# A change to a kernel

A Trainium2 kernel in raw Bass. Each change is traced through the code before it is run; then its result is given, and at the end why.

## The inputs

From the reference program:

~~~python
kernel_name = 'mk_adaln_d1_jaxref_r8_43ea11'
~~~

The reference program's inputs, by name, type and shape:

~~~text
L0_attn_x: float32 [4, 512, 256]
L0_attn_wq: float32 [256, 256]
L0_attn_wk: float32 [256, 64]
L0_attn_wv: float32 [256, 64]
L0_attn_wo: float32 [256, 256]
L0_ffn_gate_w: float32 [16, 256]
L0_ffn_expert_up_w: float32 [16, 352, 256]
L0_ffn_expert_down_w: float32 [16, 256, 176]
L0_ffn_shared_up_w: float32 [704, 256]
L0_ffn_shared_down_w: float32 [256, 352]
L0_c: float32 [4, 256]
L0_wmod: float32 [256, 1536]
~~~

## The kernel

This version passes the check below. Parts that the changes do not touch are left out, as marked.

~~~python
from contextlib import ExitStack
import numpy as np
import concourse.bass as bass
from concourse import mybir
P = 128
ALU = mybir.AluOpType
ACT = mybir.ActivationFunctionType
AX = mybir.AxisListType
F32 = mybir.dt.float32
I32 = mybir.dt.int32
U32 = mybir.dt.uint32
BF16 = mybir.dt.bfloat16
B, T, D = 4, 512, 256
NH, NKV, HD = 32, 8, 8
REP = NH // NKV
DC = D // P
QT = T // P
NT = B * QT
GH = NKV // 2
HH = NH // 2
E, I = 16, 176
G, TOPG, TOPK = 4, 2, 4
I1 = I - P
SCHUNKS = (P, P, 2 * I - 2 * P)
PARTS = 3
PR = PARTS * PARTS * HD
KR = PR + PARTS
EPS = 1e-5
NEG = -1e30
REGION = B * T + P
TILES = B * T * TOPK // P + E - 1
XT, YO = 8, 4
I2 = I // 2
ROW = D + 1 + E
DUMMY = E * REGION
ARENA = 40609
SCALE = float(HD) ** -0.5
SA, CA, GA, SB, CB, GB = (DC * n for n in range(6))
HALVES = 2 * B
GROUPS = [(q, kt) for q in range(QT) for kt in (q, *range(q))]
NG = len(GROUPS)
E_TOT = NG * GH
FIRST = {q: GROUPS.index((q, q)) for q in range(QT)}
S_HEADS = {0: 4, 1: 2, 2: 1, 3: 1}
S_PAIRS = {q: HH // (2 * S_HEADS[q]) for q in range(QT)}
S_BASE = {q: sum(S_PAIRS[k] for k in range(q)) for q in range(QT)}
S_TOT = sum(S_PAIRS.values())
WEIGH = {n: (1, n + 8) if n < 2 else (0, n - 2) for n in range(NG)}
LEAVE = {1: (1, 3), 2: (0, 0), 4: (0, 1), 7: (0, 2)}
SLOTS = 4
QBUF = 3
def adaln_block(nc, x, wq, wk, wv, wo, gate_t, up_t, down_t, shared_up_t, shared_down_t, c_t, wmod, out):
    q_parts = nc.dram_tensor("q_parts", (B, 2, PARTS, HD, HH * T), BF16, kind="Internal").ap()
    k_parts = nc.dram_tensor("k_parts", (B, PARTS, 2, HD, GH * T), BF16, kind="Internal").ap()
    mod_rows = nc.dram_tensor("mod_rows", (B, 4 * D), F32, kind="Internal").ap()
    x_rows = nc.dram_tensor("x_rows", (DUMMY + P, ROW), F32, kind="Internal").ap()
    y_sum = [nc.dram_tensor(f"y_sum{i}", (B * T + P, D), F32, kind="Internal").ap() for i in range(2)]
    y_values = nc.dram_tensor("y_values", (2, GH, REP, HD, T), F32, kind="Internal").ap()
    y_totals = nc.dram_tensor("y_totals", (2, GH * REP, T), F32, kind="Internal").ap()
    y_inverse = nc.dram_tensor("y_inverse", (2, GH * REP, T), F32, kind="Internal").ap()
    with ExitStack() as ctx:
        def sb(name, shape, dt=F32):
            return ctx.enter_context(nc.sbuf_tensor(name, shape, dt))
        def sem(name):
            return ctx.enter_context(nc.semaphore(name))
        bank = ctx.enter_context(nc.psum_tensor("bank", [P, 8, 512], F32))
# ... lines 67 to 74 left out
        X = sb("X", [P, NT, D])
# ... lines 76 to 85 left out
            def take(*dims, dt=F32):
                n = int(np.prod(dims))
                words = n // 2 if dt == BF16 else n
                piece = arena[:, place[0]:place[0] + words]
                place[0] += words
                assert place[0] <= arena.shape[1]
                if dt != F32:
                    piece = piece.bitcast(dt)
                names = "abcd"[:len(dims)]
                return piece.rearrange(f"p ({' '.join(names)}) -> p {' '.join(names)}", **dict(zip(names, dims)))
# ... lines 96 to 98 left out
        Q = [take(HH, T, dt=BF16) for i in range(QBUF)]
        K = [take(GH, T, dt=BF16) for i in (2, 0, 1)]
        K = [K[1], K[2], K[0]]
# ... lines 102 to 106 left out
        V_AT, O_AT = 30369, 34465
        take = region(V_AT)
        V = take(NT, NKV, 32)
        O = [take(REP, T) for s in range(2)]
        Yp = [take(T) for k in range(2)]
        Y = [take(T) for s in range(2)]
# ... lines 113 to 163 left out
        slots = sb("slots", [P, NT, TOPK], U32)
        few = sb("few", [P, 8, E])
        big = sb("big", [P, QT, TOPK, E])
        totals = big.rearrange("p a b c -> p (a b c)")[:, 0:64]
# ... lines 168 to 192 left out
        def credit():
            given[0] += 1
            return credits[:, given[0]:given[0] + 1]
        chained = [0]
        def link(eng, ins):
            chained[0] += 1
            ins.then_inc(s["chain"], 1)
            eng.wait_ge(s["chain"], chained[0])
        def above(eng, signal, count):
            if count > 0:
                eng.wait_ge(signal, count)
        def layer_norm(dve, b, to):
# ... lines 205 to 215 left out
            for i in range(QT):
                last = nc.vector.tensor_scalar(to(i), X[:, b * QT + i, :], ln_mv[:, i, 0:1], ln_rs[:, i:i + 1],
                                               ALU.subtract, ALU.mult)
            last.then_inc(s["xn_ready"], 1)
        MISC, OBANK = 7, 6
# ... lines 221 to 231 left out
        def pairs_after(q, slot):
            n = (q + 1) * GH
            return range(slot * S_PAIRS[q] // n, (slot + 1) * S_PAIRS[q] // n)
        def turn_banks(b):
            return ((0, 1), 2) if b == 0 else ((3, 4), 5) if b == 1 else ((7, 6), 7)
        def norm_start(dve, b0, b1):
# ... lines 238 to 245 left out
            for t in range(b0 * QT, b1 * QT):
                last = nc.vector.scalar_tensor_tensor(out=rows[:, t, 0:D], in0=X[:, t, :], scalar=norm_mv[:, t, 0:1],
                                                      in1=gate_bc[:, t // QT, 3, :], op0=ALU.subtract, op1=ALU.mult)
            last.then_inc(s["centred"], 1)
        def deviation2(act, b0, b1):
            act.wait_ge(s["norm_mv"], 1 + (b0 > 0))
            nc.scalar.activation(norm_sd[:, b0 * QT:b1 * QT], norm_mv[:, b0 * QT:b1 * QT, 1], ACT.Sqrt,
                                 bias=eps[:, :]).then_inc(s["ln_sdev"], 1)
        def norm_end(dve, b0, b1):
            dve.wait_ge(s["ln_sdev"], B + 1 + (b0 > 0))
            nc.vector.reciprocal(norm_rs[:, b0 * QT:b1 * QT], norm_sd[:, b0 * QT:b1 * QT]).then_inc(s["inverse_sd"], 1)
            dve.wait_ge(s["centred"], 1 + (b0 > 0))
            dve.wait_ge(s["inverse_sd"], 1 + (b0 > 0))
            for t in range(b0 * QT, b1 * QT):
                last = nc.vector.scalar_tensor_tensor(out=rows[:, t, 0:D], in0=rows[:, t, 0:D],
                                                      scalar=norm_rs[:, t:t + 1], in1=gate_bc[:, t // QT, 2, :],
                                                      op0=ALU.mult, op1=ALU.add)
                if t % QT == QT - 1:
                    last.then_inc(s["norm2"], 1)
        PLACE = {}
# ... lines 266 to 274 left out
        with nc.Block() as block:
            @block.sync
            def _(sp):
                def load_x(b):
                    sp.dma_start(X[:, b * QT:b * QT + QT, :], x[b].rearrange("(t p) d -> p t d", p=P)).then_inc(x_in[b], 16)
                def store_parts(b):
                    i = b % 2
                    sp.wait_ge(s["low_done"], b + 1)
                    sp.dma_start(q_parts[b].rearrange("h j d (n t) -> (d n) (h j) t", n=HH),
                                 parts[i][:, 0:2, :, :].rearrange("p h j t -> p (h j) t")).then_inc(q_out[i], 16)
                    sp.dma_start(k_parts[b].rearrange("j h d (g t) -> (h d g) j t", g=GH),
                                 parts[i][0:64, 2, :, :]).then_inc(q_out[i], 16)
                def load_half(u):
                    b, h, i = u // 2, u % 2, u % QBUF
                    for n in range(PARTS):
                        rows_ = slice(PARTS * HD * n, PARTS * HD * n + PARTS * HD)
                        sp.dma_start(Q[i][rows_, :, :].rearrange("p n t -> p (n t)"),
                                     q_parts[b, h].rearrange("j d m -> (j d) m")).then_inc(q_in[i], 16)
                        sp.dma_start(K[i][rows_, :, :].rearrange("p g t -> p (g t)"),
                                     k_parts[b, n, h].unsqueeze(0).to_broadcast([PARTS, HD, GH * T])).then_inc(k_in[i], 16)
                def put_negm(u, q):
                    n = QT * u + q
                    sp.wait_ge(s["nm_split"], 4 * n + 4)
                    for j in range(PARTS):
                        sp.dma_start(Q[u % QBUF][PR + j:PR + j + 1, :, q * P:q * P + P],
                                     nm_parts[q % 2][:, j, :]).then_inc(nm_in[q % 2], 16)
                def send_values(u):
                    h = u % 2
                    sp.wait_ge(s["o_free"], QT * u + QT)
                    above(sp, y_in[h], 32 * (u // 2))
                    for g in range(GH):
                        sp.dma_start(y_values[h, g].rearrange("r d t -> d r t"),
                                     O[h][32 * g:32 * g + HD, :, :]).then_inc(y_out[h], 16)
                        sp.dma_start(y_totals[h, g * REP:g * REP + REP, :].unsqueeze(0),
                                     O[h][32 * g + HD:32 * g + HD + 1, :, :]).then_inc(y_out[h], 16)
                def fetch_values(u):
                    h = u % 2
                    sp.wait_ge(y_out[h], 128 * (u // 2 + 1))
                    above(sp, s["y_ready"], u)
                    if u % 2 == 0:
                        above(sp, s["x2_ready"], u)
                    sp.dma_start(totals, y_totals[h].rearrange("n (a t) -> (n a) t", a=P // (GH * REP))).then_inc(t_in[h], 16)
                    sp.dma_start(Yp[0][:, :], y_values[h].rearrange("g r d t -> (g r d) t")).then_inc(y_in[h], 16)
                def spread_inverse(u):
                    h = u % 2
                    sp.wait_ge(s["inverted"], u + 1)
                    sp.dma_start(y_inverse[h].rearrange("n (a t) -> (n a) t", a=P // (GH * REP)), inverse
                                 ).then_inc(i_out[h], 16)
                    sp.wait_ge(i_out[h], 16 * (u // 2 + 1))
                    sp.dma_start(Yp[1][:, :], y_inverse[h].unsqueeze(1).to_broadcast([GH * REP, HD, T])).then_inc(y_in[h], 16)
# ... lines 325 to 400 left out
                def load(t):
                    row = sp.value_load(tile_row[0:1, t:t + 1], min_val=0, max_val=DUMMY)
                    sp.dma_start(xt[t % XT], x_rows[bass.ds(row, P), :]).then_inc(xt_in[t % XT], 16)
# ... lines 404 to 422 left out
            def _(pe):
                def turn_x(b):
                    pe.wait_ge(s["xn_ready"], b + 1)
                    above(pe, s["h_ready"], DC * b)
                    for c in range(DC):
                        for i in range(QT):
                            last = nc.tensor.transpose(bank[:, c, i * P:i * P + P], xn[:, i, c * P:c * P + P], ident[:, :])
                    last.then_inc(s["tr_done"], 1)
# ... lines 431 to 454 left out
                def gate_rows():
                    pe.wait_ge(s["wg_in"], 16)
                    for k in range(2):
                        for c in range(DC):
                            last = nc.tensor.matmul(bank[0:B, 6 + k, :], sc_sb[:, c, :],
                                                    wmod_sb[:, c, GA * P + 512 * k:GA * P + 512 * k + 512],
                                                    start=(c == 0), stop=(c == DC - 1))
                    last.then_inc(s["gate_mm"], 1)
# ... lines 463 to 481 left out
                def scores(u, n, g):
                    k, (q, kt) = u % QBUF, GROUPS[n]
                    if kt == q and g == 0:
                        pe.wait_ge(nm_in[q % 2], 48 * ((QT * u + q) // 2 + 1))
                    tile = E_TOT * u + GH * n + g
                    above(pe, s["st_free"], tile - 1)
                    nc.tensor.matmul(bank[:, 4 + tile % 2, :], K[k][0:KR, g, kt * P:kt * P + P],
                                     Q[k][0:KR, g * REP:g * REP + REP, q * P:q * P + P], start=True, stop=True,
                                     skip_group_check=True).then_inc(s["st_ready"], 1)
                def weigh_values(u, n):
                    b, h, (q, kt) = u // 2, u % 2, GROUPS[n]
                    pe.wait_ge(s["st_free"], E_TOT * u + GH * n + GH)
                    if kt == q:
                        pe.wait_ge(s["p_ready"], GH * (QT * u + q) + GH)
                        above(pe, s["o_free"], QT * u + q)
                    for g in range(GH):
                        last = nc.tensor.matmul(bank[32 * g:32 * g + 32, OBANK, :], V[:, b * QT + kt, h * GH + g, :],
                                                probs[:, (NG * u + n) % SLOTS, g, :], start=(kt == q),
                                                stop=(kt == max(q - 1, 0)), skip_group_check=True)
                    last.then_inc(s["av_done"], 1)
                def turn_max(u, q):
                    use = misc_use["turn", u, q]
                    pe.wait_ge(s["s_free"], S_TOT * u + S_BASE[q] + S_PAIRS[q])
                    above(pe, s["misc_free"], use)
                    nc.tensor.transpose(bank[0:HH, MISC, 0:P], negm[u % 2][:, q, :], ident[:, :]).then_inc(s["misc_ready"], 1)
                def project(b, w):
                    use = misc_use["project", b, w]
                    pe.wait_ge(s["y_ready"], 2 * b + 2)
                    above(pe, s["misc_free"], use)
                    for i in range(2):
                        t = (2 * w + i) * P
                        for h in range(2):
                            last = nc.tensor.matmul(bank[:, MISC, i * D:i * D + D], Y[h][:, t:t + P], wo_sb[:, h, :],
                                                    start=(h == 0 and i == 0), stop=(h == 1), skip_group_check=True)
                    last.then_inc(s["misc_ready"], 1)
# ... lines 517 to 566 left out
                def turn(b):
                    (k0, k1), _ = turn_banks(b)
                    pe.wait_ge(s["norm2"], b + 1)
                    if b == B - 1:
                        pe.wait_ge(s["ys_ready"], 2)
                    for c, k in enumerate((k0, k1)):
                        for i in range(QT):
                            last = nc.tensor.transpose(bank[:, k, i * P:i * P + P],
                                                       rows[:, b * QT + i, c * P:c * P + P], ident[:, :])
                    last.then_inc(s["tr_done"], 1)
# ... lines 577 to 582 left out
                def logits(b):
                    _, k2 = turn_banks(b)
                    pe.wait_ge(s["h_ready"], DC * (B + b) + DC)
                    for i in range(QT):
                        for c in range(DC):
                            t = b * T + i * P
                            last = nc.tensor.matmul(bank[:, k2, i * E:i * E + E], h2T[:, c, t:t + P], gate_sb[:, c, :],
                                                    start=(i == 0 and c == 0), stop=(c == DC - 1),
                                                    skip_group_check=True)
                    last.then_inc(s["lg_done"], 1)
                def shared_up(n, k):
                    v = 3 * n + k
                    if n > 0:
                        pe.wait_ge(s["sh_a"], v - 2)
                    w = SCHUNKS[k]
                    for i in range(2):
                        c0 = i * 2 * I + k * P
                        for c in range(DC):
                            last = nc.tensor.matmul(bank[0:w, 2 * k + i, :], ws_up[:, c, c0:c0 + w],
                                                    h2T[:, c, n * T:n * T + T], start=(c == 0), stop=(c == DC - 1))
                    last.then_inc(s["sh_up"], 1)
# ... lines 604 to 635 left out
                def project_last(w):
                    if w == 0:
                        pe.wait_ge(s["y_ready"], HALVES)
                    else:
                        pe.wait_ge(s["pos_used"], 1)
                    for i in range(2):
                        t = (2 * w + i) * P
                        for h in range(2):
                            last = nc.tensor.matmul(bank[:, 7 - w, i * D:i * D + D], Y[h][:, t:t + P], wo_sb[:, h, :],
                                                    start=(h == 0 and i == 0), stop=(h == 1), skip_group_check=True)
                    last.then_inc(s["y_mm"], 1)
# ... lines 647 to 678 left out
                def turn_rows(t):
                    pe.wait_ge(xt_in[t % XT], 16 * (t // XT) + 16)
                    above(pe, s["xT_ready"], t - 1)
                    for c in range(DC):
                        last = nc.tensor.transpose(bank[:, t % 2, c * P:c * P + P],
                                                   xt[t % XT][:, c * P:c * P + P], ident[:, :])
                    last.then_inc(s["tx_done"], 1)
                def expert_of(t):
                    return pe.value_load(tile_expert[0:1, t:t + 1], min_val=0, max_val=E - 1)
                def up(t, e):
                    w = w_up.rearrange("p e c n -> p (e c n)")
                    pe.wait_ge(s["xT_ready"], t + 1)
                    above(pe, s["a_ready"], t - 1)
                    for c in range(DC):
                        last = nc.tensor.matmul(bank[:, 2 + t % 2, 0:2 * I], xT[t % 2][:, c, :],
                                                w[:, bass.ds(e * (DC * 2 * I) + c * 2 * I, 2 * I)],
                                                start=(c == 0), stop=(c == DC - 1))
                    last.then_inc(s["up_done"], 1)
                def turn_act(t):
                    pe.wait_ge(s["a_ready"], t + 1)
                    above(pe, s["aT_ready"], t - 1)
                    for c in range(2):
                        last = nc.tensor.transpose(bank[0:I2, 4 + t % 2, c * P:c * P + P],
                                                   act_g[t % 2][:, c * I2:c * I2 + I2], ident[:, :])
                    last.then_inc(s["ta_done"], 1)
                def down(t, e):
                    pe.wait_ge(s["aT_ready"], t + 1)
                    above(pe, s["yo_ready"], t - 1)
                    for c in range(2):
                        w = w_down[c].rearrange("p e n -> p (e n)")
                        last = nc.tensor.matmul(bank[:, 6 + t % 2, 0:D], actT[t % 2][0:I2, c, :],
                                                w[0:I2, bass.ds(e * D, D)], start=(c == 0), stop=(c == 1))
                    last.then_inc(s["dn_done"], 1)
# ... lines 712 to 730 left out
                def deviation(b):
                    act.wait_ge(s["ln_stats"], b + 1)
                    nc.scalar.activation(ln_sd[:, :], ln_mv[:, :, 1], ACT.Sqrt,
                                         bias=eps[:, :]).then_inc(s["ln_sdev"], 1)
                def modulate(b):
                    act.wait_ge(s["tr_done"], b + 1)
                    above(act, s["qkv_done"], 3 * (b - 1))
                    for c in range(DC):
                        nc.scalar.activation(hT[b % 2][:, c, :], bank[:, c, :], ACT.Identity,
                                             bias=mod[:, SA + c, b:b + 1],
                                             scale=mod[:, CA + c, b:b + 1]).then_inc(s["h_ready"], 1)
# ... lines 742 to 771 left out
                def out_of_psum(u, q):
                    h = u % 2
                    cum = NG * u + FIRST[q] + q + 1
                    act.wait_ge(s["av_done"], cum)
                    if q == 0:
                        above(act, y_out[h], 128 * (u // 2))
                    if (u, q) == (0, 0):
                        act.wait_ge(s["counted"], 1)
                        act.wait_ge(s["gate_out"], 16)
                    nc.scalar.activation(O[h][:, :, q * P:q * P + P],
                                         bank[:, OBANK, :].rearrange("p (r t) -> p r t", r=REP),
                                         ACT.Copy).then_inc(s["o_free"], 1)
# ... lines 784 to 804 left out
                def out_of_psum_turned(b):
                    act.wait_ge(s["tr_done"], B + b + 1)
                    for c, k in enumerate(turn_banks(b)[0]):
                        nc.scalar.activation(h2T[:, c, b * T:b * T + T], bank[:, k, :], ACT.Copy).then_inc(s["h_ready"], 1)
                out_of_psum_turned(0)
                def logits_out(b):
                    act.wait_ge(s["lg_done"], b + 1)
                    nc.scalar.activation(logit[:, b * QT:b * QT + QT, :],
                                         bank[:, turn_banks(b)[1], 0:QT * E].rearrange("p (i e) -> p i e", i=QT),
                                         ACT.Copy).then_inc(s["lg_ready"], 1)
                def exponential(m):
                    act.wait_ge(s["subtracted"], m + 1)
                    nc.scalar.activation(rt[:, 0], rt[:, 0], ACT.Exp).then_inc(s["exp_l"], 1)
                def shared_silu(n, k):
                    v = 3 * n + k
                    act.wait_ge(s["sh_up"], v + 1)
                    if n > 0:
                        act.wait_ge(s["sh_a"], v - 2)
                    nc.scalar.activation(sg[k][0:SCHUNKS[k]], bank[0:SCHUNKS[k], 2 * k, :],
                                         ACT.Silu).then_inc(s["sh_silu"], 1)
                def store(n):
                    for h in range(2):
                        act.wait_ge(s["sh_down"], 2 * n + h + 1)
                        if n > 0:
                            act.wait_ge(ys_out[h], 16 * n)
                        nc.scalar.activation(y_shared[:, h], bank[:, 7 - h, :].rearrange("p (t d) -> p t d", t=2),
                                             ACT.Copy).then_inc(s["ys_ready"], 1)
                        act.wait_ge(s["ys_ready"], 2 * n + h + 1)
                        t = n * T + 2 * h * P
                        act.dma_start(y_sum[0][t:t + 2 * P, :].rearrange("(t p) d -> p t d", p=P),
                                      y_shared[:, h]).then_inc(ys_out[h], 16)
# ... lines 836 to 854 left out
                def rows_out_of_psum(t):
                    act.wait_ge(s["tx_done"], t + 1)
                    above(act, s["up_done"], t - 1)
                    nc.scalar.activation(xT[t % 2].rearrange("p c n -> p (c n)"), bank[:, t % 2, 0:DC * P],
                                         ACT.Copy).then_inc(s["xT_ready"], 1)
                def silu(t):
                    act.wait_ge(s["up_done"], t + 1)
                    above(act, s["ta_done"], t - 1)
                    nc.scalar.activation(act_g[t % 2], bank[:, 2 + t % 2, 0:I], ACT.Silu).then_inc(s["silu_done"], 1)
                def act_out_of_psum(t):
                    act.wait_ge(s["ta_done"], t + 1)
                    above(act, s["dn_done"], t - 1)
                    nc.scalar.activation(actT[t % 2][0:I2].rearrange("p c n -> p (c n)"), bank[0:I2, 4 + t % 2, 0:2 * P],
                                         ACT.Copy).then_inc(s["aT_ready"], 1)
# ... lines 869 to 880 left out
            def _(gp):
                n = [0]
                def step(ins):
                    n[0] += 1
                    ins.then_inc(s["pchain"], 1)
                    gp.wait_ge(s["pchain"], n[0])
                def low(b):
                    mid, low_ = parts[b % 2][:, :, 1, :], parts[b % 2][:, :, 2, :]
                    gp.wait_ge(s["mid_done"], 2 * b + 2)
                    nc.gpsimd.tensor_tensor(low_[:, 0:2], res[:, 0:2, :], mid[:, 0:2], ALU.subtract)
                    nc.gpsimd.tensor_tensor(low_[0:64, 2], res[0:64, 2, :], mid[0:64, 2],
                                            ALU.subtract).then_inc(s["low_done"], 1)
                def mask(u, n, g):
                    block_ = probs[:, (NG * u + n) % SLOTS, g, :].rearrange("p (r t) -> p r t", r=REP)
                    gp.wait_ge(s["st_free"], E_TOT * u + GH * n + g + 1)
                    nc.gpsimd.affine_select(out=block_, in_=block_, compare_op=ALU.is_ge, fill=0.0, base=0,
                                            pattern=[[0, REP], [1, P]], channel_multiplier=-1).then_inc(s["p_ready"], 1)
# ... lines 898 to 917 left out
                    nc.gpsimd.memset(K[i][64:96, :, :], 1.0).then_inc(s["k_ones"], 1)
                    gp.wait_ge(s["k_ones"], i + 1)
                low(0)
                gp.wait_ge(s["const_done"], 1)
                step(nc.gpsimd.tensor_copy(ident_bf[:, :], ident[:, :]))
                step(nc.gpsimd.memset(mask_qk[:, :, :], 0.0))
                nc.gpsimd.affine_select(out=mask_qk[:, :, :], in_=mask_qk[:, :, :], compare_op=ALU.is_ge,
                                        fill=NEG, base=0, pattern=[[0, REP], [-1, P]],
                                        channel_multiplier=1).then_inc(s["consts"], 1)
                for b in range(1, B):
                    low(b)
                step(nc.gpsimd.memset(before_bf[:, :], 1.0))
                step(nc.gpsimd.memset(ones_bf[:, :], 1.0))
                step(nc.gpsimd.memset(earlier[:, :, :], 1.0))
                step(nc.gpsimd.affine_select(out=before_bf[:, :], in_=before_bf[:, :], compare_op=ALU.is_gt,
                                             fill=0.0, base=0, pattern=[[1, P]], channel_multiplier=-1))
                step(nc.gpsimd.affine_select(out=earlier[:, :, :], in_=earlier[:, :, :], compare_op=ALU.is_gt,
                                             fill=0.0, base=0, pattern=[[1, E], [-1, E]], channel_multiplier=0))
                at_ = 0
                for step_, num, cm in ((REGION, E, 0), (P, E, 0), (P, NT, 1), (1, TOPK, 0), (1, TILES, 0),
                                       (P, TILES, 0), (0, 1, 1)):
                    step(nc.gpsimd.iota(counts_i[:, at_:at_ + num], [[step_, num]], 0, cm))
                    at_ += num
                nc.gpsimd.tensor_copy(counts[:, :], counts_i[:, :]).then_inc(s["counted"], 1)
                for q in range(QT - 1):
                    split(0, q)
                for u in range(HALVES):
                    for q in range(QT):
                        for g in range(GH):
                            mask(u, FIRST[q], g)
                            if g == 2 and q == 0:
                                split(u, QT - 1)
                            elif g == 2 and u + 1 < HALVES:
                                split(u + 1, q - 1)
                    if u == 0:
                        gp.wait_ge(s["counted"], 1)
                        nc.gpsimd.memset(fill[:, :], 0.0).then_inc(s["numbered"], 1)
                        gp.wait_ge(s["numbered"], 1)
                        nc.gpsimd.tensor_scalar(fill[:, D:D + 1].bitcast(U32), PLACE["partition"], float(B * T), None,
                                                ALU.add).then_inc(s["filled"], 1)
                        nc.gpsimd.tensor_copy(rows[:, :, D].bitcast(U32), PLACE["token"]).then_inc(s["numbered"], 1)
                        nc.gpsimd.tensor_copy(taken[:, :], PLACE["first"]).then_inc(s["numbered"], 1)
                gp.wait_ge(s["st_ready"], E_TOT * HALVES)
                gp.wait_ge(s["numbered"], 3)
                for m in range(B):
                    gp.wait_ge(s["routed"], m + 1)
                    for i in range(QT):
                        for k in range(TOPK):
                            t = m * QT + i
                            gp.indirect_dma_start(x_rows, bass.IndirectOffsetOnAxis(ap=slots[:, t, k:k + 1], axis=0),
                                                  rows[:, t, :], None).then_inc(s["rows_out"], 16)
                def add_rows(t):
                    gp.wait_ge(s["yo_ready"], t + 1)
                    above(gp, scat[t % 2], 16 * (t // 2))
                    gp.indirect_dma_start(y_sum[t % 2],
                                          bass.IndirectOffsetOnAxis(ap=xt[t % XT][:, D:D + 1].bitcast(U32), axis=0),
                                          yo[t % YO], None, compute_op=ALU.add).then_inc(scat[t % 2], 16)
                gp.wait_ge(s["y_zero"], 32)
                for h in range(2):
                    gp.wait_ge(ys_out[h], 16 * B)
                for t in range(TILES):
                    add_rows(t)
            @block.vector
            def _(dve):
                def norm(b):
                    dve.wait_ge(x_in[b], 16)
                    layer_norm(dve, b, lambda i: xn[:, i, :])
                def residue(b):
                    q0 = 2 if b % 2 == 0 else 6
                    dve.wait_ge(s["qkv_high"], 2 * b + 2)
                    above(dve, s["low_done"], b)
                    mine = parts[b % 2]
                    nc.vector.tensor_tensor(res[:, 0:2, :], bank[:, q0:q0 + 2, :], mine[:, 0:2, 0, :], ALU.subtract)
                    nc.vector.tensor_tensor(res[0:64, 2, :], bank[0:64, 4, :], mine[0:64, 2, 0, :],
                                            ALU.subtract).then_inc(s["res1"], 1)
                def gate_rows():
                    dve.wait_ge(s["gate_mm"], 1)
                    gates = (bank[0:B, 6, 0:D], bank[0:B, 7, D:2 * D])
                    for k, g_ps in enumerate(gates):
                        nc.vector.tensor_scalar(row_sgn[0:B, k, :], g_ps, 0.0, 2.0, ALU.is_ge, ALU.mult)
                        last = nc.vector.tensor_scalar(row_abs[0:B, k, :], g_ps, -1.0, 0.25, ALU.mult, ALU.max)
                    link(dve, last)
                    for k, g_ps in enumerate(gates):
                        last = nc.vector.tensor_tensor(row_abs[0:B, k, :], g_ps, row_abs[0:B, k, :], ALU.max)
                    nc.vector.tensor_copy(row_mod[0:B, 2, :], bank[0:B, 6, D:2 * D])
                    link(dve, nc.vector.tensor_scalar(row_mod[0:B, 3, :], bank[0:B, 7, 0:D], 1.0, None, ALU.add))
                    nc.vector.scalar_tensor_tensor(out=row_mod[0:B, 0:2, :], in0=row_sgn[0:B], scalar=-1.0,
                                                   in1=row_abs[0:B], op0=ALU.add,
                                                   op1=ALU.mult).then_inc(s["gate_rows"], 1)
                def maxima(u, q, i):
                    heads, n = S_HEADS[q], (q + 1) * P
                    pair = S_TOT * u + S_BASE[q] + i
                    buf = 2 * (pair % 2)
                    dve.wait_ge(s["s_ready"], pair + 1)
                    view = bank[:, buf:buf + 2, 0:heads * n].rearrange("p j (i n) -> p j i n", i=heads)
                    to = negm[u % 2][:, q, 2 * i * heads:2 * i * heads + 2 * heads].rearrange("p (j i) -> p j i", j=2)
                    nc.vector.tensor_reduce(to, view, AX.X, ALU.max, negate=True).then_inc(s["s_free"], 1)
                def take_max(u, q):
                    k = QT * u + q
                    dve.wait_ge(s["misc_ready"], misc_use["turn", u, q] + 1)
                    above(dve, s["nm_split"], 4 * (k - 1))
                    nc.vector.tensor_copy(nm_rows[q % 2][:, :], bank[0:HH, MISC, 0:P]).then_inc(s["misc_free"], 1)
                def invert(u):
                    dve.wait_ge(t_in[u % 2], 16 * (u // 2 + 1))
                    nc.vector.reciprocal(inverse, totals).then_inc(s["inverted"], 1)
                def normalise(u):
                    dve.wait_ge(y_in[u % 2], 32 * (u // 2 + 1))
                    nc.vector.tensor_tensor(Y[u % 2][:, :], Yp[0][:, :], Yp[1][:, :], ALU.mult).then_inc(s["y_ready"], 1)
                def residual(b, w):
                    use = misc_use["project", b, w]
                    if (b, w) == (0, 0):
                        dve.wait_ge(s["gate_bc"], 16)
                    dve.wait_ge(s["misc_ready"], use + 1)
                    above(dve, s["x2_ready"], 2 * b + w)
                    g1 = gate_bc[:, b, 0, :].unsqueeze(1).to_broadcast([P, 2, D])
                    x_ = X[:, b * QT + 2 * w:b * QT + 2 * w + 2, :]
                    nc.vector.tensor_tensor(prod[:, :, :], bank[:, MISC, :].rearrange("p (i d) -> p i d", i=2), g1,
                                            ALU.mult).then_inc(s["misc_free"], 1)
                    dve.wait_ge(s["misc_free"], use + 1)
                    nc.vector.tensor_tensor(x_, x_, prod[:, :, :], ALU.add).then_inc(s["x2_ready"], 1)
                def half(u):
                    for n, (q, kt) in enumerate(GROUPS):
                        for g in range(GH):
                            slot = GH * (n - FIRST[q]) + g
                            if u + 1 < HALVES:
                                for i in pairs_after(q, slot):
                                    maxima(u + 1, q, i)
                            if (n, g) == (0, 2):
                                take_max(u, QT - 1)
                            elif kt == q and g == 2 and u + 1 < HALVES:
                                take_max(u + 1, q - 1)
                            if u > 0 and (n, g) == (5, 2):
                                invert(u - 1)
                            if u > 0 and (n, g) == (8, 2):
                                normalise(u - 1)
                            if u % 2 == 0 and u > 0 and (n, g) in ((9, 1), (9, 3)):
                                residual(u // 2 - 1, g // 2)
                            if u == HALVES - 1 and (n, g) == (1, 0):
                                dve.wait_ge(s["x2_ready"], 2 * (B - 1))
                                norm_start(dve, 0, B - 1)
                link(dve, nc.vector.memset(eps[:, :], EPS))
                norm(0)
                dve.wait_ge(s["mod_done"], 1)
                mod_ps = bank[:, 7, 0:2 * DC * B].rearrange("p (m b) -> p m b", b=B)
                nc.vector.tensor_copy(mod[:, SA:SA + DC, :], mod_ps[:, SA:SA + DC, :]).then_inc(s["mod_used"], 1)
                nc.vector.tensor_scalar(mod[:, CA:CA + DC, :], mod_ps[:, CA:CA + DC, :], 1.0, None,
                                        ALU.add).then_inc(s["mod_used"], 1)
                norm(1)
                norm(2)
                residue(0)
                norm(3)
                for b in range(1, B):
                    residue(b)
                for q in range(QT):
                    for i in range(S_PAIRS[q]):
                        maxima(0, q, i)
                    if q == 1:
                        gate_rows()
                    if q > 0:
                        take_max(0, q - 1)
                for u in range(HALVES):
                    half(u)
                norm_end(dve, 0, B - 1)
                count = [0]
                def step(ins):
                    count[0] += 1
                    ins.then_inc(s["route"], 1)
                    dve.wait_ge(s["route"], count[0])
                def over(a, k):
                    return a.unsqueeze(2).to_broadcast([P, QT, k])
                expd, score, msk, rank, sel, w, pos, tmp = (rt[:, i] for i in range(8))
                mx, total, inv, kept = (few[:, i, 0:QT] for i in range(4))
                def before(v, k, to):
                    mine = v[:, :, 0:k].unsqueeze(3).to_broadcast([P, QT, k, k])
                    other = v[:, :, 0:k].unsqueeze(2).to_broadcast([P, QT, k, k])
                    tri = earlier[:, 0:k, 0:k].unsqueeze(1).to_broadcast([P, QT, k, k])
                    greater, equal = (c.rearrange("p a b -> p (a b)")[:, 0:QT * k * k]
                                      .rearrange("p (t i j) -> p t i j", t=QT, i=k) for c in cmp)
                    step(nc.vector.tensor_tensor(greater, other, mine, ALU.is_gt))
                    step(nc.vector.tensor_tensor(equal, other, mine, ALU.is_equal))
                    step(nc.vector.tensor_tensor(equal, equal, tri, ALU.mult))
                    step(nc.vector.tensor_tensor(greater, greater, equal, ALU.add))
                    step(nc.vector.tensor_reduce(to[:, :, 0:k], greater, AX.X, ALU.add))
                def begin(m):
                    dve.wait_ge(s["lg_ready"], m + 1)
                    lg = logit[:, m * QT:m * QT + QT, :]
                    step(nc.vector.tensor_reduce(mx, lg, AX.X, ALU.max))
                    nc.vector.tensor_tensor(expd, lg, over(mx, E), ALU.subtract).then_inc(s["subtracted"], 1)
                def choose(m):
                    dve.wait_ge(s["exp_l"], m + 1)
                    step(nc.vector.tensor_reduce(total, expd, AX.X, ALU.add))
                    step(nc.vector.reciprocal(inv, total))
                    step(nc.vector.tensor_tensor(score, expd, over(inv, E), ALU.mult))
                    by_group = score.rearrange("p t (g e) -> p t g e", g=G)
                    step(nc.vector.tensor_reduce(tmp[:, :, 0:G], by_group, AX.X, ALU.max))
                    before(tmp, G, rank)
                    step(nc.vector.tensor_scalar(tmp[:, :, 0:G], rank[:, :, 0:G], float(TOPG), None, ALU.is_lt))
                    step(nc.vector.tensor_tensor(msk.rearrange("p t (g e) -> p t g e", g=G), by_group,
                                                 tmp[:, :, 0:G].unsqueeze(3).to_broadcast([P, QT, G, E // G]),
                                                 ALU.mult))
                    before(msk, E, rank)
                    if m > 0:
                        dve.wait_ge(s["pos_done"], m)
                    nc.vector.tensor_scalar(sel_bf[:, :, :], rank, float(TOPK), None,
                                            ALU.is_lt).then_inc(s["sel_ready"], 1)
                    step(nc.vector.tensor_scalar(sel, rank, float(TOPK), None, ALU.is_lt))
                    step(nc.vector.tensor_tensor(w, msk, sel, ALU.mult))
                    step(nc.vector.tensor_reduce(kept, w, AX.X, ALU.add))
                    step(nc.vector.tensor_scalar(mx, kept, 1e-20, None, ALU.add))
                    step(nc.vector.reciprocal(inv, mx))
                    step(nc.vector.tensor_tensor(rows[:, m * QT:m * QT + QT, D + 1:ROW], w, over(inv, E), ALU.mult))
                def place(m):
                    dve.wait_ge(s["pos_done"], m + 1)
                    ps = bank[:, 6, 0:QT * E].rearrange("p (t e) -> p t e", t=QT)
                    step(nc.vector.tensor_tensor(pos, ps, taken[:, :].unsqueeze(1).to_broadcast([P, QT, E]), ALU.add))
                    nc.vector.tensor_tensor(taken[:, :], taken[:, :], bank[:, 6, QT * E:QT * E + E],
                                            ALU.add).then_inc(s["pos_used"], 1)
                    dve.wait_ge(s["pos_used"], m + 1)
                    if m == B - 1:
                        nc.vector.tensor_copy(pad_row[:, :], taken[0:1, :]).then_inc(s["run_done"], 1)
                    wide = [P, QT, TOPK, E]
                    step(nc.vector.tensor_tensor(big[:, :, :, :], rank.unsqueeze(2).to_broadcast(wide),
                                                 PLACE["slot"].unsqueeze(1).unsqueeze(3).to_broadcast(wide),
                                                 ALU.is_equal))
                    step(nc.vector.tensor_tensor(big[:, :, :, :], big[:, :, :, :], pos.unsqueeze(2).to_broadcast(wide),
                                                 ALU.mult))
                    step(nc.vector.tensor_reduce(slot_f[:, :, :], big[:, :, :, :], AX.X, ALU.add))
                    nc.vector.tensor_copy(slots[:, m * QT:m * QT + QT, :], slot_f[:, :, :]).then_inc(s["routed"], 1)
                def last_residual(w):
                    dve.wait_ge(s["y_mm"], w + 1)
                    g1 = gate_bc[:, B - 1, 0, :].unsqueeze(1).to_broadcast([P, 2, D])
                    t = (B - 1) * QT + 2 * w
                    nc.vector.tensor_tensor(prod[:, :, :], bank[:, 7 - w, :].rearrange("p (i d) -> p i d", i=2), g1,
                                            ALU.mult).then_inc(s["added"], 1)
                    dve.wait_ge(s["added"], 2 * w + 1)
                    nc.vector.tensor_tensor(X[:, t:t + 2, :], X[:, t:t + 2, :], prod[:, :, :],
                                            ALU.add).then_inc(s["added"], 1)
                    dve.wait_ge(s["added"], 2 * w + 2)
                def shared_gated(n):
                    for k, w in enumerate(SCHUNKS):
                        dve.wait_ge(s["sh_silu"], 3 * n + k + 1)
                        if n >= 2:
                            dve.wait_ge(s["sh_down"], 2 * n - 2)
                        nc.vector.tensor_tensor(aT[n % 2][0:w, k, :], bank[0:w, 2 * k + 1, :], sg[k][0:w],
                                                ALU.mult).then_inc(s["sh_a"], 1)
                def tables():
                    n, tiles, start, end = (few[:, i, :] for i in range(4, 8))
                    step(nc.vector.tensor_tensor(n, taken[:, :], PLACE["first"], ALU.subtract))
                    square = [P, E, E]
                    ee = cmp[0][:, 0:E, :]
                    step(nc.vector.tensor_tensor(ee, n.unsqueeze(2).to_broadcast(square),
                                                 PLACE["k128"].unsqueeze(1).to_broadcast(square), ALU.is_gt))
                    step(nc.vector.tensor_reduce(tiles, ee, AX.X, ALU.add))
                    step(nc.vector.tensor_tensor(ee, earlier[:, :, :], tiles.unsqueeze(1).to_broadcast(square),
                                                 ALU.mult))
                    step(nc.vector.tensor_reduce(start, ee, AX.X, ALU.add))
                    step(nc.vector.tensor_tensor(end, start, tiles, ALU.add))
                    wide = [1, TILES, E]
                    past, weighed = (c[0:1, 0:TILES, :] for c in cmp)
                    step(nc.vector.tensor_tensor(past, PLACE["tile"][0:1].unsqueeze(2).to_broadcast(wide),
                                                 end[0:1].unsqueeze(1).to_broadcast(wide), ALU.is_ge))
                    step(nc.vector.tensor_tensor(weighed, past, tiles[0:1].unsqueeze(1).to_broadcast(wide), ALU.mult))
                    step(nc.vector.tensor_reduce(tab[:, 0, :], past, AX.X, ALU.add))
                    step(nc.vector.tensor_reduce(tab[:, 1, :], weighed, AX.X, ALU.add))
                    step(nc.vector.scalar_tensor_tensor(out=tab[:, 2, :], in0=tab[:, 1, :], scalar=-float(P),
                                                        in1=PLACE["tile128"][0:1], op0=ALU.mult, op1=ALU.add))
                    step(nc.vector.scalar_tensor_tensor(out=tab[:, 1, :], in0=tab[:, 0, :], scalar=float(REGION),
                                                        in1=tab[:, 2, :], op0=ALU.mult, op1=ALU.add))
                    step(nc.vector.tensor_scalar(tile_row[:, :], tab[:, 1, :], float(DUMMY), None, ALU.min))
                    nc.vector.tensor_scalar(tile_expert[:, :], tab[:, 0, :], float(E - 1), None,
                                            ALU.min).then_inc(s["table"], 1)
                dve.wait_ge(s["numbered"], 3)
                begin(0)
                for m in range(B):
                    choose(m)
                    if m == 1:
                        last_residual(0)
                        last_residual(1)
                    place(m)
                    if m + 1 < B:
                        begin(m + 1)
                    if m == 0:
                        dve.wait_ge(y_in[1], 32 * B)
                        for q in range(QT):
                            nc.vector.reciprocal(Yp[1][:, q * P:q * P + P],
                                                 Yp[1][:, q * P:q * P + P]).then_inc(s["inverted"], 1)
                        dve.wait_ge(s["inverted"], HALVES - 1 + QT)
                        normalise(HALVES - 1)
                    shared_gated(m)
                    if m == 1:
                        norm_start(dve, B - 1, B)
                        norm_end(dve, B - 1, B)
                tables()
                dve.wait_ge(s["sh_down"], 2 * B)
                def gated(t):
                    dve.wait_ge(s["silu_done"], t + 1)
                    nc.vector.tensor_tensor(act_g[t % 2], bank[:, 2 + t % 2, I:2 * I], act_g[t % 2],
                                            ALU.mult).then_inc(s["a_ready"], 1)
                def weigh(t):
                    e = dve.value_load(tile_expert[0:1, t:t + 1], min_val=0, max_val=E - 1)
                    dve.wait_ge(s["dn_done"], t + 1)
                    above(dve, scat[t % 2], 16 * ((t - YO) // 2 + 1))
                    nc.vector.tensor_scalar(yo[t % YO], bank[:, 6 + t % 2, 0:D], xt[t % XT][:, bass.ds(e + D + 1, 1)],
                                            None, ALU.mult).then_inc(s["yo_ready"], 1)
                dve.wait_ge(s["table"], 1)
                gated(0)
                for t in range(TILES + 1):
                    if t + 1 < TILES:
                        gated(t + 1)
                    if t > 0:
                        weigh(t - 1)
                for b in range(B):
                    x_b = X[:, b * QT:b * QT + QT, :]
                    g2 = gate_bc[:, b, 1, :].unsqueeze(1).to_broadcast([P, QT, D])
                    dve.wait_ge(back[b], 32)
                    nc.vector.tensor_tensor(y_back[:, b, 0], y_back[:, b, 0], y_back[:, b, 1],
                                            ALU.add).then_inc(s["fin"], 1)
                    dve.wait_ge(s["fin"], 3 * b + 1)
                    nc.vector.tensor_tensor(y_back[:, b, 0], y_back[:, b, 0], g2, ALU.mult).then_inc(s["fin"], 1)
                    dve.wait_ge(s["fin"], 3 * b + 2)
                    nc.vector.tensor_tensor(x_b, x_b, y_back[:, b, 0], ALU.add).then_inc(s["fin"], 1)
def kernel(L0_attn_x, L0_attn_wq, L0_attn_wk, L0_attn_wv, L0_attn_wo, L0_ffn_gate_w, L0_ffn_expert_up_w,
           L0_ffn_expert_down_w, L0_ffn_shared_up_w, L0_ffn_shared_down_w, L0_c, L0_wmod):
    import numpy as np
    import concourse.bacc as bacc
    from concourse.bass_utils import run_bass_kernel_spmd
    def cols(w, *dims, order):
        a = np.asarray(w)
        n = a.shape[0]
        return a.reshape(n, *dims).transpose(0, *(1 + i for i in order)).reshape(n, -1)
    a = np.asarray
    wq = cols(L0_attn_wq, 2, HH, HD, order=(0, 2, 1))
    wk = cols(L0_attn_wk, 2, GH, HD, order=(0, 2, 1))
    arrays = {
        "x": a(L0_attn_x), "wq": wq, "wk": wk, "wv": a(L0_attn_wv), "wo": a(L0_attn_wo),
        "gate_t": a(L0_ffn_gate_w).T, "up_t": a(L0_ffn_expert_up_w).transpose(0, 2, 1),
        "down_t": a(L0_ffn_expert_down_w).transpose(0, 2, 1), "shared_up_t": a(L0_ffn_shared_up_w).T,
        "shared_down_t": a(L0_ffn_shared_down_w).T, "c_t": a(L0_c).T, "wmod": a(L0_wmod),
    }
    arrays = {k: np.ascontiguousarray(v) for k, v in arrays.items()}
    nc = bacc.Bacc("TRN2", target_bir_lowering=False, num_devices=1)
    args = [nc.dram_tensor(k, v.shape, mybir.dt.from_np(v.dtype), kind="ExternalInput").ap() for k, v in arrays.items()]
    out = nc.dram_tensor("out", (B, T, D), F32, kind="ExternalOutput").ap()
    adaln_block(nc, *args, out)
    r = run_bass_kernel_spmd(nc, [arrays], core_ids=[0])
    return r.results[0]["out"]
~~~

## The check

Each version is built for the chip and then run in the instruction-level simulator with its race detector on. The run must end, and the outputs must be finite and agree with the reference within bounds. A version can fail by a data race, a semaphore race, a deadlock, NaN or inf, wrong values, a read of memory that it has not written, or a refusal by the build. The simulator fills memory that was never written with NaN and refuses most reads of bytes that still belong to an earlier tile. The race detector takes semaphore waits and drains, with what follows from them, as order. Queue order serves between TensorE's matmuls and transposes, except in the row-tile case below; on another engine it does not order a compute instruction's write after an earlier compute instruction's read, whatever the distance. It also counts as data races, when nothing orders them, two engines on one PSUM bank and 32-partition quadrant, reads included; two matmuls from different row tiles of one tiling mode into one bank and quadrant; and two Pool instructions in which different Q7 cores both read or both write the same 16 partitions, the cores being counted from each operand's start partition. A wait on an engine's compute instruction covers its earlier compute instructions. Most reads of SBUF or PSUM bytes last written under another tensor's name are refused, padding included.

## Change 1, to the kernel above

~~~diff
--- before.py
+++ after.py
@@ -1115,6 +1115,9 @@
                     step(nc.vector.tensor_tensor(msk.rearrange("p t (g e) -> p t g e", g=G), by_group,
                                                  tmp[:, :, 0:G].unsqueeze(3).to_broadcast([P, QT, G, E // G]),
                                                  ALU.mult))
+                    step(nc.vector.max(few[:, 4, 0:8], msk[:, 0, :]))
+                    step(nc.vector.match_replace(few[:, 5, :], few[:, 4, 0:8], msk[:, 0, :], -1.0))
+                    step(nc.vector.tensor_tensor_scan(few[:, 6, :], few[:, 5, :], few[:, 7, :], 0.0, ALU.mult, ALU.add))
                     before(msk, E, rank)
                     if m > 0:
                         dve.wait_ge(s["pos_done"], m)
~~~

### Trace

1. The diff has one hunk, in `choose(m)`, between the `msk` product and `before(msk, E, rank)`. It adds three VectorE instructions, each inside `step`:
- `max` writes `few[:, 4, 0:8]` from `msk[:, 0, :]`.
- `match_replace` writes `few[:, 5, :]` from `few[:, 4, 0:8]` and `msk[:, 0, :]`, with -1.0.
- `tensor_tensor_scan` writes `few[:, 6, :]` from `few[:, 5, :]` and `few[:, 7, :]`, with initial value 0.0, mult and add.

No PSUM bank is touched. The only semaphore touched is `s["route"]`.

2. Shapes. `few = sb("few", [P, 8, E])` with E = 16 is float32, so each row `few[:, i, :]` is [128, 16] and rows 0 to 7 exist. `few[:, 4, 0:8]` is [128, 8]. `msk` is `rt[:, 2]`, used as [P, QT, E] in `before(msk, E, rank)`, so `msk[:, 0, :]` is [128, 16]. Indices 4, 5, 6 and 7 are all in range. All operands start at partition 0, so the two-input quadrant rule that the Trainium skill gives for VectorE is not touched.

3. Could the extra increments break the `route` count? `step` does `count[0] += 1`, `ins.then_inc(s["route"], 1)` and `dve.wait_ge(s["route"], count[0])`. Each addition raises both sides by one. Over m = 0, 1, 2, 3 that is twelve more increments, each waited on by the same queue. With c steps before the `max` at m = 0, the three waits are c+1, c+2 and c+3, and each is met by its own instruction. The printed lines show no other engine waiting on `route`. The count closes.

4. Is each added instruction ordered with its neighbours? The `msk` product is in a `step`, so its completion is waited for before `max` reads `msk`. `max` completes before `match_replace` reads `few[:, 4, 0:8]`, and `match_replace` completes before the scan reads `few[:, 5, :]`. The scan completes before `before(msk, E, rank)` starts, which reads `msk`, still unchanged since none of the three writes it. At m = 1 the rewriting of rows 4 to 6 follows waits that cover the earlier reads.

5. Do rows 4 to 6 hold something live? `mx, total, inv, kept = (few[:, i, 0:QT] for i in range(4))` uses rows 0 to 3, columns 0 to 3. `n, tiles, start, end = (few[:, i, :] for i in range(4, 8))` is in `tables()`, which runs after the whole `for m in range(B)` loop. `tables` writes `n` at row 4, `tiles` at row 5 and `start` at row 6 before it reads each of them. No useful value is overwritten, and the scan's result in row 6 has no later reader before `start` replaces it.

6. Who writes `few[:, 7, :]` before the scan reads it? At m = 0 the accesses to `few` in DVE order are: `begin(0)` writes `mx` at row 0; `choose(0)` writes `total` at row 1 and `inv` at row 2; then the new lines write rows 4, 5 and 6. Row 3 (`kept`) comes later. Row 7 is `end`, and its only printed write is `step(nc.vector.tensor_tensor(end, start, tiles, ALU.add))` in `tables()`. That call stands after the loop over m, so the scans at m = 0, 1, 2 and 3 all precede it.

7. Could some other name fill row 7? `few` is its own `sb` allocation, not a `take` piece of the arena, so no arena writer reaches it under that name. The Pool memsets printed name `fill`, `K`, `mask_qk`, `before_bf`, `ones_bf` and `earlier`; none names `few`. Parts of `layer_norm`, `norm_start` and the Pool preamble are left out and are not guessed at. The printed uses treat `few` as scratch written before each use, with row 7 first written as `end`.

8. What does the scan do with those bytes? `few[:, 7, :]` is its second tensor operand, sixteen words in each of 128 partitions, and the add takes it at every element. Never-written memory holds NaN in the simulator, so the result in row 6 is NaN from the first element. That row reaches no output, but the operand read itself is of unwritten memory, which the check counts as a failure whether or not the result is used.

9. Weighing. The order, the semaphore count and the shapes close. The one fault lies on every schedule: in `choose(0)`, `tensor_tensor_scan` reads `few[:, 7, :]` before its first printed writer, `end` in `tables()`. The NaN it makes on the way is a consequence of that read. The forecast is a failure by a read of memory never written.

Verdict before the run: it reads memory that it has not written, or goes out of bounds (chance of passing: 4 in 100).

### Result

The version read memory that it had not written, or went out of bounds.

~~~text
RuntimeError: Attempt to read data for sbuf tensor few (id: 41) accessed memory that's uninitialized
~~~

## Trying a fix

Steps 6 and 8 found it: the message's `few` (id 41) is the scan's second operand `few[:, 7, :]`, sixteen words per partition, unwritten until `end` in `tables()`. The row needs a completed write before the scan; a stepped memset directly above it supplies one.

~~~diff
--- before.py
+++ after.py
@@ -1118,4 +1118,5 @@
                     step(nc.vector.max(few[:, 4, 0:8], msk[:, 0, :]))
                     step(nc.vector.match_replace(few[:, 5, :], few[:, 4, 0:8], msk[:, 0, :], -1.0))
+                    step(nc.vector.memset(few[:, 7, :], 0.0))
                     step(nc.vector.tensor_tensor_scan(few[:, 6, :], few[:, 5, :], few[:, 7, :], 0.0, ALU.mult, ALU.add))
                     before(msk, E, rank)
~~~

The memset covers all 128 partitions and sixteen columns of row 7, and `step` waits for it before the scan reads. It adds four increments of `route`, each counted and waited on by VectorE. Each later memset follows the previous scan's wait, and `tables()` rewrites `end` before reading it. With addend and start 0.0 the scan stays finite. The remaining risk is a fault that the stopped run hid, which looks small. Chance of passing: 95 in 100.

The patched version passed the check.

The pass confirms that the unwritten input was the only fault the check met; the patched version was not run on a chip. The patch cures the fault: the scan adds defined zeros, and all three added instructions stay. It gives up no part of the change. No printed line in the loop over `m` rewrites row 7, so one stepped memset before the loop should also serve, though no run tested that.

## Why change 1 failed

The deciding rule is the check's: a VectorE instruction's read of memory that the version has not written is refused, whether or not the result is used. Before the change, the printed lines read row 7 of `few` only as `end`, after the `step` in `tables()` that writes it, so these lines were safe.

On a chip (not run) the scan would read leftover bytes into row 6. By the printed lines nothing reads row 6 until `tables()` rewrites it as `start`, so the outputs would be untouched and the objection is the checker's.

The trace in hindsight. Step 6 decided it, with its list of the accesses to `few` up to the scan. The recounts hold: three steps over four trips of `m` give twelve increments, and rows 4 to 6 are rewritten by `tables()` before use. Step 8 spoke of NaN reaching row 6; the run stopped at the read, so that value was not seen. Step 7 left the omitted parts of `layer_norm`, `norm_start` and the Pool preamble unjudged. The two runs bear out its reading: bytes of `few` were still unwritten when read, and writing row 7 alone let the patched version pass.

To carry over. When an added instruction borrows a row of a shared scratch tensor as an input, find that row's first writer in program order, row by row. A name such as `end`, bound to it in a later function, is a hint that its first write may stand there; the list of its writers decides.
